# A change to a kernel

A Trainium2 kernel in raw Bass. Each change is traced through the code before it is run; then its result is given, and at the end why.

## The inputs

The reference program's inputs, by name, type and shape:

~~~text
x: float32 [2, 256, 512]
ctx_4096: float32 [2, 512, 512]
g_xattn: float32 [2]
g_ffn: float32 [2]
L0_xattn_Wq: float32 [512, 4096]
L0_xattn_Wk: float32 [512, 1024]
L0_xattn_Wv: float32 [512, 1024]
L0_xattn_Wo: float32 [4096, 512]
L0_xattn_q_norm_w: float32 [128]
L0_xattn_k_norm_w: float32 [128]
L0_ffn_gate_w: float32 [512, 8]
L0_ffn_up_w: float32 [512, 1024]
L0_ffn_down_w: float32 [1024, 512]
L0_ffn_fc1_w: float32 [512, 256]
L0_ffn_fc2_w: float32 [256, 512]
L0_ffn_expert_w: float32 [256, 256]
L0_ffn_ln_gamma: float32 [512]
L0_ffn_ln_beta: float32 [512]
L1_xattn_Wq: float32 [512, 512]
L1_xattn_Wk: float32 [512, 128]
L1_xattn_Wv: float32 [512, 128]
L1_xattn_Wo: float32 [512, 512]
L1_ffn_w_gate: float32 [256, 512]
L1_ffn_s_wgate: float32 [256]
L1_ffn_w_up: float32 [256, 512]
L1_ffn_s_wup: float32 [256]
L1_ffn_w_down: float32 [512, 256]
L1_ffn_s_wdown: float32 [512]
L1_ffn_inv_gate: float32 [512]
L1_ffn_inv_up: float32 [512]
L1_ffn_inv_inter: float32 [256]
~~~

## The kernel

This version passes the check below. Parts that the changes do not touch are left out, as marked.

~~~python
from contextlib import ExitStack
import concourse.bass as bass
from concourse import mybir
fp32 = mybir.dt.float32
f32r = mybir.dt.float32r
bf16 = mybir.dt.bfloat16
ALU = mybir.AluOpType
ACT = mybir.ActivationFunctionType
AX = mybir.AxisListType
P = 128
B, SQ, SC, HID = 2, 256, 512, 512
ROWS = B * SQ
RT = ROWS // P
KT = HID // P
HEADS, KVH, D0 = 32, 8, 128
GRP = HEADS // KVH
SKV = SC + SQ
KVT = SKV // P
NKT = B * KVT
LATENT_TILES = [b * KVT + SC // P + i for b in range(B) for i in range(SQ // P)]
CTX_TILES = [b * KVT + i for b in range(B) for i in range(SC // P)]
D1 = HID // HEADS
# ... lines 23 to 27 left out
def f32(ap):
    return ap.bitcast(fp32)
# ... lines 30 to 45 left out
def attn0(nc, S, ctx, A):
    sb, sem = S.sb_in(ctx), S.sem_in(ctx)
# ... lines 48 to 53 left out
    xn = q_rows
# ... lines 55 to 58 left out
    xn_done, tr_done, hi_done, lo_done, wq_hi = sem("xn_done"), sem("tr_done"), sem("hi_done"), sem("lo_done"), sem("wq_hi")
# ... lines 60 to 74 left out
    score = [ps(f"score{i}", [P, 1024], fp32) for i in range(2)]
# ... lines 76 to 91 left out
    pe_q, act_q, pe_kv, act_kv, v_lo = sem("pe_q"), sem("act_q"), sem("pe_kv"), sem("act_kv"), sem("v_lo")
# ... lines 93 to 104 left out
    with nc.Block() as block:
# ... lines 106 to 127 left out
        def _(pool):
# ... lines 129 to 149 left out
            pool.memset(S.ident[:], 0.0).then_inc(const_done, 1)
# ... lines 151 to 162 left out
            pool.tensor_tensor(wkvL[:], S.wkv_stage[:], f32(wkvH[:]), ALU.subtract).then_inc(wkv_split, 1)
            rsqrt_items(0)
            def turn(g):
# ... lines 166 to 168 left out
                pool.wait_ge(pe_q, RT * g + RT)
# ... lines 170 to 185 left out
        def _(act):
# ... lines 187 to 190 left out
            def split_inputs():
                act.wait_ge(S.wq_in, 16)
                for k in range(KT):
                    act.activation(wqH[:, k, :], S.wqo_stage[:, k, :], ACT.Copy).then_inc(wq_hi, 1)
                for t, tile in enumerate(LATENT_TILES):
                    act.wait_ge(tr_done, t + 1)
                    act.activation(S.kvH[:, :, tile * P:(tile + 1) * P],
                                   tbank[t % 2][:].rearrange("p (k n) -> p k n", k=KT), ACT.Copy).then_inc(hi_done, 1)
                for i, tile in enumerate(CTX_TILES):
                    act.wait_ge(ctx_in[i // (SC // P)], 16)
                    act.activation(S.kvH[:, :, tile * P:(tile + 1) * P], ctx_stage[:, :, i * P:(i + 1) * P],
                                   ACT.Copy).then_inc(ctx_hi, 1)
                act.wait_ge(S.wkv_in, 16)
                act.activation(wkvH[:], S.wkv_stage[:], ACT.Copy).then_inc(wkv_split, 1)
# ... lines 205 to 207 left out
            def evac_q(g, t):
                act.wait_ge(pe_q, RT * g + t + 1)
# ... lines 210 to 221 left out
            def hi(g, name, out, scale=1.0):
                c = at[name]
                act.wait_ge(pe_t, TC * g + c + 1)
                act.activation(out, tbank[c % 2][:], ACT.Copy, scale=scale).then_inc(t_hi, 1)
# ... lines 226 to 237 left out
            def hi_o(g, h):
                act.wait_ge(t_lo, TC * g + at["r", h] + 1)
                act.activation(oTH[:, h, :], o_norm[:], ACT.Copy).then_inc(o_hi, 1)
# ... lines 241 to 290 left out
        def _(dve):
            def split_inputs():
# ... lines 293 to 295 left out
                for t in range(RT):
                    dve.tensor_scalar(xn[:, t, :], S.X[:, t, :], mv[:, t, 0:1], rstd[:, t:t + 1],
                                      ALU.subtract, ALU.mult).then_inc(xn_done, 1)
                for t, tile in enumerate(LATENT_TILES):
                    dve.wait_ge(hi_done, t + 1)
                    dve.tensor_tensor(S.kvL[:, :, tile * P:(tile + 1) * P],
                                      tbank[t % 2][:].rearrange("p (k n) -> p k n", k=KT),
                                      f32(S.kvH[:, :, tile * P:(tile + 1) * P]), ALU.subtract).then_inc(lo_done, 1)
                dve.wait_ge(small_in, 64)
                dve.tensor_tensor(S.wqk[:], vecs[:, 0:1], vecs[:, 1:2], ALU.mult).then_inc(wqk_step, 1)
                dve.wait_ge(wqk_step, 1)
                dve.tensor_scalar(S.wqk[:], S.wqk[:], float(D0) ** -0.5, None, ALU.mult).then_inc(wqk_step, 1)
                for i, tile in enumerate(CTX_TILES):
                    dve.wait_ge(ctx_hi, i + 1)
                    dve.tensor_tensor(S.kvL[:, :, tile * P:(tile + 1) * P], ctx_stage[:, :, i * P:(i + 1) * P],
                                      f32(S.kvH[:, :, tile * P:(tile + 1) * P]), ALU.subtract).then_inc(ctx_lo, 1)
# ... lines 312 to 317 left out
            def sum_squares(g, it):
# ... lines 319 to 321 left out
                dve.tensor_reduce(ss[:, a:a + n], sq[:, it % 3, 0:n], AX.X, ALU.add).then_inc(ss_done, 1)
                dve.wait_ge(ss_done, 2 * (NIT * g + it) + 1)
                dve.tensor_scalar(ss[:, a:a + n], ss[:, a:a + n], 1.0 / D0, RMS_EPS,
                                  ALU.mult, ALU.add).then_inc(ss_done, 1)
            def normalise(g, it):
                (rows, n), a = item(it), GRP * it
                dve.wait_ge(rn_done, NIT * g + it + 1)
                dve.tensor_tensor(rows, rows, rn[:, a:a + n].unsqueeze(2).to_broadcast([P, n, D0]),
                                  ALU.mult).then_inc(normed, 1)
            def v_lo_part(g, c):
                kv = pbank[c % 4].rearrange("p (t n) -> p t n", t=2)
                dve.tensor_tensor(vL[:, 2 * c:2 * c + 2, :], kv[:, :, D0:2 * D0],
                                  f32(vH[:, 2 * c:2 * c + 2, :]), ALU.subtract).then_inc(v_lo, 1)
# ... lines 335 to 362 left out
            def normalise_o(g, h):
# ... lines 364 to 366 left out
                dve.tensor_tensor(o_norm[:], obank[h % 2][:], o_norm[:], ALU.mult).then_inc(t_lo, 1)
# ... lines 368 to 381 left out
            def add_out(g, t):
                dve.wait_ge(pe_wo, RT * g + t + 1)
                dve.scalar_tensor_tensor(S.X[:, t, :], obank[t % 2][:], S.tanh_g[:, 0:1], S.X[:, t, :],
                                         ALU.mult, ALU.add).then_inc(x_add, 1)
# ... lines 386 to 414 left out
        def _(pe):
            def project_q(g, t):
                if t == 0:
                    pe.wait_ge(wq_split, NS * g + NS)
                cols = slice(LATENT_TILES[t] * P, (LATENT_TILES[t] + 1) * P)
# ... lines 420 to 422 left out
                i.then_inc(pe_q, 1)
            def project_kv(g):
                pe.wait_ge(wkv_split, NS * g + NS)
                for c in range(NKV):
# ... lines 427 to 430 left out
                    for j in range(2):
                        cols = slice((2 * c + j) * P, (2 * c + j + 1) * P)
# ... lines 433 to 454 left out
            def scores(g, u):
                h, b = u // 2, u % 2
                if b == 0 and h:
                    pe.wait_ge(t_lo, TC * g + at["q", h] + 1)
                if h == 0:
                    pe.wait_ge(t_lo, TC * g + at["k", 1 + b] + 1)
                for m in (2 * u, 2 * u + 1):
                    if u:
                        pe.wait_ge(s_exp, 16 * g + m - 1)
                    q = slice(b * SQ + (m % 2) * P, b * SQ + (m % 2 + 1) * P)
                    for k0, n in ((0, 512), (512, 256)):
                        keys = slice(b * SKV + k0, b * SKV + k0 + n)
                        i = mm3(pe, score[m % 2][:, k0:k0 + n], (qTH[:, h, q], qTL[:, h, q]),
                                (kTH[:, keys], kTL[:, keys]), True, True)
                    i.then_inc(pe_s, 1)
# ... lines 470 to 475 left out
            def times_v(g, u, j):
# ... lines 477 to 480 left out
                for kt in range(2):
                    key = b * KVT + 2 * j + kt
                    part = slice(kt * 256, (kt + 1) * 256)
# ... lines 484 to 533 left out
            for t in range(RT):
                pe.wait_ge(xn_done, t + 1)
                if t >= 2:
                    pe.wait_ge(lo_done, t - 1)
                for k in range(KT):
                    i = pe.transpose(tbank[t % 2][:, k * P:(k + 1) * P], xn[:, t, k * P:(k + 1) * P], S.ident[:])
                i.then_inc(tr_done, 1)
# ... lines 541 to 547 left out
                transpose_k(0, i)
            scores(0, 0)
            turns(pe, turn, last)
# ... lines 551 to 556 stand in the diff
    (fc1H, fc1L), (fc2H, fc2L) = (tuple(w[:].rearrange("p (t n) -> p t n", n=n) for w in (fcH, fcL))
                                  for n in (LAT, HID))
    expertH, expertL = sb("expertH", [P, NL, LAT], f32r), sb("expertL", [P, NL, LAT], f32r)
    gateH, gateL = sb("gateH", [P, KT, NE], f32r), sb("gateL", [P, KT, NE], f32r)
# ... lines 561 to 567 stand in the diff
         m[:, (NI + NL) * ROWS:(NI + 2 * NL) * ROWS].rearrange("p (t n) -> p t n", n=ROWS))
        for m in (kv[:].rearrange("p k n -> p (k n)") for kv in (S.kvH, S.kvL)))
    logits, top, route = sb("f_logits", [P, RT, NE], fp32), sb("f_top", [P, RT, 8], fp32), sb("f_route", [P, RT], fp32)
    stats, mv, rstd = sb("f_stats", [P, RT, 6], fp32), sb("f_mv", [P, RT, 2], fp32), sb("f_rstd", [P, RT], fp32)
    stats2, mv2, rstd2 = sb("f_stats2", [P, RT, 6], fp32), sb("f_mv2", [P, RT, 2], fp32), sb("f_rstd2", [P, RT], fp32)
    bank = [ps(f"f_bank{i}", [P, 512], fp32) for i in range(8)]
# ... lines 574 to 579 left out
    logitsT, logitsT_done, pe_logits = sb("f_logitsT", [NE, ROWS], fp32), sem("logitsT_done"), sem("pe_logits")
# ... lines 581 to 596 left out
    stats_done, rstd_step, xn_done, tr_done, xnT_done = sem("f_stats_done"), sem("f_rstd_step"), sem("f_xn_done"), sem("f_tr_done"), sem("f_xnT_done")
    xnT_lo, lat_lo, exp_lo = sem("f_xnT_lo"), sem("lat_lo"), sem("exp_lo")
    pe_up, relu_done, h_done, h_hi, h_lo = sem("pe_up"), sem("relu_done"), sem("h_done"), sem("h_hi"), sem("h_lo")
    pe_gate, logits_done, top_done, route_done = sem("pe_gate"), sem("logits_done"), sem("top_done"), sem("route_done")
# ... lines 601 to 606 stand in the diff
            def load(c):
                if c >= 3:
                    sp.wait_ge(w_split, 2 * (c - 2))
# ... lines 610 to 617 left out
            for b in range(B):
                sp.wait_ge(k_lo, b + 1)
                for r in range(2):
                    sp.dma_start(S.k_dram[r, :, b * SC:(b + 1) * SC], f32(S.part[b][:, r, :])).then_inc(S.k_out, 16)
            sp.wait_ge(S.k_out, 64)
            for s in range(2):
                S.load_k(sp, s, s)
            for c in range(5, len(chunks)):
# ... lines 626 to 631 stand in the diff
                zero = S.zero[:].unsqueeze(1).to_broadcast(list(lo.shape))
                pool.tensor_tensor(hi, stage, zero, ALU.add).then_inc(done, 1)
                pool.wait_ge(done, base + 1)
                pool.tensor_tensor(lo, stage, f32(hi), ALU.subtract).then_inc(done, 1)
# ... lines 636 to 650 left out
        def _(dve):
            layernorm_stats(dve, S.X, stats, mv, stats_done)
            dve.wait_ge(rstd_step, 2)
            for t in range(RT):
                dve.tensor_scalar(xn[:, t, :], S.X[:, t, :], mv[:, t, 0:1], rstd[:, t:t + 1],
                                  ALU.subtract, ALU.mult).then_inc(xn_done, 1)
            for b in range(B):
                dve.wait_ge(k_hi, b + 1)
                dve.tensor_tensor(S.part[b][:, 1, :], bank[4 + b][:], f32(S.part[b][:, 0, :]),
                                  ALU.subtract).then_inc(k_lo, 1)
            for t in range(RT):
                dve.wait_ge(xnT_done, t + 1)
                dve.tensor_tensor(xnTL[:, :, t * P:(t + 1) * P], bank[t % 2][:].rearrange("p (k n) -> p k n", k=KT),
                                  f32(xnTH[:, :, t * P:(t + 1) * P]), ALU.subtract).then_inc(xnT_lo, 1)
            for i in range(NL):
                dve.wait_ge(lat_done, i + 1)
                dve.tensor_tensor(latTL[:, i, :], bank[i][:], f32(latTH[:, i, :]), ALU.subtract).then_inc(lat_lo, 1)
# ... lines 668 to 672 left out
            def h_lo_part(i):
                dve.wait_ge(h_hi, i + 1)
                dve.tensor_tensor(hTL[:, i, :], relu[:, i % RT, :], f32(hTH[:, i, :]), ALU.subtract).then_inc(h_lo, 1)
            for i in range(NI):
                dve.wait_ge(relu_done, i + 1)
                dve.tensor_tensor(relu[:, i % RT, :], relu[:, i % RT, :], relu[:, i % RT, :], ALU.mult).then_inc(h_done, 1)
                if i:
                    h_lo_part(i - 1)
                if i == 1:
                    for e in range(NL):
                        dve.wait_ge(exp_done, e + 1)
                        dve.tensor_tensor(expTL[:, e, :], bank[6 + e][:], f32(expTH[:, e, :]), ALU.subtract).then_inc(exp_lo, 1)
            h_lo_part(NI - 1)
            dve.wait_ge(route_done, 1)
            dve.wait_ge(w_in["affine"], 32)
            def tile_stats(x, stats_t, mv_t, done, base):
# ... lines 689 to 699 stand in the diff
                dve.scalar_tensor_tensor(y[:, t, :], y[:, t, :], mv2[:, t, 0:1], gamma[:],
                                         ALU.subtract, ALU.mult).then_inc(affine_step, 1)
                dve.wait_ge(affine_step, 3 * t + 1)
                dve.wait_ge(rstd2_step, 2 * t + 2)
                dve.scalar_tensor_tensor(y[:, t, :], y[:, t, :], rstd2[:, t:t + 1], beta[:],
                                         ALU.mult, ALU.add).then_inc(affine_step, 1)
                dve.wait_ge(affine_step, 3 * t + 2)
                dve.scalar_tensor_tensor(S.X[:, t, :], y[:, t, :], S.tanh_g[:, 2:3], S.X[:, t, :],
# ... lines 708 to 713 stand in the diff
                act.wait_ge(pe_k, b + 1)
                act.activation(S.part[b][:, 0, :], bank[4 + b][:], ACT.Copy).then_inc(k_hi, 1)
            for c in range(2):
                act.wait_ge(pe_v, c + 1)
                act.activation(S.v_rows[:, 4 * c:4 * c + 4, :], bank[6 + c][:].rearrange("p (t n) -> p t n", t=4),
                               ACT.Copy).then_inc(v_done, 1)
            for t in range(RT):
                act.wait_ge(tr_done, t + 1)
                act.activation(xnTH[:, :, t * P:(t + 1) * P], bank[t % 2][:].rearrange("p (k n) -> p k n", k=KT),
                               ACT.Copy).then_inc(xnT_done, 1)
            act.wait_ge(pe_gate, 1)
            act.activation(logitsT[:], bank[2][0:NE, :], ACT.Copy).then_inc(logitsT_done, 1)
            for i in range(NL):
                act.wait_ge(pe_lat, i + 1)
                act.activation(latTH[:, i, :], bank[i][:], ACT.Copy).then_inc(lat_done, 1)
            act.wait_ge(pe_logits, 1)
            act.activation(logits[:].rearrange("p t n -> p (t n)"), bank[3][:, 0:RT * NE], ACT.Copy).then_inc(logits_done, 1)
            def h_hi_part(i):
                act.wait_ge(h_done, i + 1)
                act.activation(hTH[:, i, :], relu[:, i % RT, :], ACT.Copy).then_inc(h_hi, 1)
            for i in range(NI):
# ... lines 735 to 737 left out
                act.activation(relu[:, i % RT, :], bank[4 + i % 2][:], ACT.Relu).then_inc(relu_done, 1)
                if i:
                    h_hi_part(i - 1)
                if i == 1:
                    for e in range(NL):
                        act.wait_ge(pe_exp, e + 1)
                        act.activation(expTH[:, e, :], bank[6 + e][:], ACT.Copy).then_inc(exp_done, 1)
            h_hi_part(NI - 1)
            for t in range(RT):
                act.wait_ge(pe_down, t + 1)
# ... lines 748 to 753 stand in the diff
            for b in range(B):
                cols = slice(b * SKV, b * SKV + SC)
                for k in range(KT):
                    i = mm3(pe, bank[4 + b][:], (S.wkvH[:, k, 0:KV1], S.wkvL[:, k, 0:KV1]),
                            (S.kvH[:, k, cols], S.kvL[:, k, cols]), k == 0, k == KT - 1)
                i.then_inc(pe_k, 1)
            for c in range(2):
                for j in range(4):
                    tile = CTX_TILES[4 * c + j]
                    cols = slice(tile * P, (tile + 1) * P)
                    for k in range(KT):
                        i = mm3(pe, bank[6 + c][:, j * KV1:(j + 1) * KV1], (S.kvH[:, k, cols], S.kvL[:, k, cols]),
                                (S.wkvH[:, k, KV1:2 * KV1], S.wkvL[:, k, KV1:2 * KV1]), k == 0, k == KT - 1)
                i.then_inc(pe_v, 1)
            for t in range(RT):
                pe.wait_ge(xn_done, t + 1)
# ... lines 770 to 773 left out
                i.then_inc(tr_done, 1)
# ... lines 775 to 781 left out
            def from_xn(out, wH, wL, j):
                cols = slice(j * P, (j + 1) * P)
# ... lines 784 to 786 left out
            for j in range(NL):
                from_xn(bank[j][:], fc1H, fc1L, j).then_inc(pe_lat, 1)
# ... lines 789 to 792 left out
            pe.wait_ge(k_lo, B)
            def up_tile(j):
# ... lines 795 to 798 left out
                from_xn(bank[4 + j % 2][:], upH, upL, j).then_inc(pe_up, 1)
# ... lines 800 to 804 left out
            for j in range(NL):
                cols = slice(j * P, (j + 1) * P)
# ... lines 807 to 815 left out
            for t in range(RT):
                rows = slice(t * P, (t + 1) * P)
                for k in range(NI):
# ... lines 819 to 822 left out
                    i = mm3(pe, bank[t][:], (hTH[:, k, rows], hTL[:, k, rows]), (downH[:, k, :], downL[:, k, :]),
# ... lines 824 to 826 left out
                    pe.wait_ge(w_split, ready["fc2"])
                for k in range(NL):
# ... lines 829 to 834 stand in the diff
        self.S, self.A, self.free = S, A, free
        self.inv_gate, self.inv_up = sb("inv_gate", [P, HID], fp32), sb("inv_up", [P, HID], fp32)
        self.inv_inter, self.s_down = sb("inv_inter", [P, INT1], fp32), sb("s_down", [P, HID], fp32)
        self.s_gate, self.s_up = sb("s_gate", [P, INT1], fp32), sb("s_up", [P, INT1], fp32)
        self.xb, self.inter = sb("g_xb", [P, RT, HID], bf16), sb("g_inter", [P, RT, INT1], bf16)
        self.e, self.q2 = sb("g_e", [P, RT, INT1], fp32), sb("g_q2", [P, RT, INT1], fp32)
        self.q2T = sb("g_q2T", [P, INT1 // P, ROWS], f32r)
        self.scale, self.inv = sb("g_scale", [P, RT, 2], fp32), sb("g_inv", [P, RT, 2], fp32)
# ... lines 843 to 845 left out
        self.wdnH, self.wdnL = (w[:].rearrange("p t n -> p (t n)").rearrange("p (t n) -> p t n", n=HID)
# ... lines 847 to 855 left out
        self.out_ready, self.stored = sem("g_out_ready"), sem("g_stored")
    def w_pieces(self):
        S = self.S
# ... lines 859 to 861 left out
        A, S = self.A, self.S
# ... lines 863 to 869 left out
    def split_hi(self, act, n):
        stage, hi, _ = self.w_pieces()[n]
        act.wait_ge(self.w_in, 3 * 16)
        act.activation(hi, stage, ACT.Copy).then_inc(self.w_hi, 1)
    def split_lo(self, dve, n):
        stage, hi, lo = self.w_pieces()[n]
        dve.wait_ge(self.w_hi, n + 1)
        dve.tensor_tensor(lo, stage, f32(hi), ALU.subtract).then_inc(self.w_lo, 1)
    def sync(self, sp):
        for t in range(RT):
            sp.wait_ge(self.out_ready, t + 1)
            sp.dma_start(self.A.out.rearrange("b (t p) d -> p (b t) d", p=P)[:, t, :],
                         self.S.X[:, t, :]).then_inc(self.stored, 16)
        sp.wait_ge(self.stored, 16 * RT)
# ... lines 884 to 889 left out
    def vector(self, dve, add_out, x_add):
        S, free = self.S, self.free
        q, gate, up = free.q, free.gate, free.up
        def statistics(t):
            add_out(t)
            dve.wait_ge(x_add, t + 1)
            dve.bn_stats(self.stats[:, t, :], S.X[:, t, :]).then_inc(self.stats_done, 1)
            dve.wait_ge(self.stats_done, 2 * t + 1)
            dve.bn_aggr(self.mv[:, t, :], self.stats[:, t, :]).then_inc(self.stats_done, 1)
        def layernorm(t):
            dve.wait_ge(self.rstd_step, 2 * t + 2)
            dve.tensor_scalar(self.xb[:, t, :], S.X[:, t, :], self.mv[:, t, 0:1], self.rstd[:, t:t + 1],
                              ALU.subtract, ALU.mult).then_inc(self.xb_done, 1)
        def quantise(rows, scale, inv, step, done, base):
            n = rows.shape[1]
            dve.tensor_reduce(scale, rows, AX.X, ALU.max, apply_absolute_value=True).then_inc(step, 1)
            dve.wait_ge(step, base + 1)
            dve.tensor_scalar(scale, scale, 1.0 / QMAX, 1e-8, ALU.mult, ALU.max).then_inc(step, 1)
            dve.wait_ge(step, base + 2)
            dve.reciprocal(inv, scale).then_inc(step, 1)
            dve.wait_ge(step, base + 3)
            for i in range(n):
                dve.tensor_scalar(rows[:, i, :], rows[:, i, :], inv[:, i:i + 1], ROUND, ALU.mult, ALU.add).then_inc(step, 1)
# ... lines 913 to 917 left out
        def gate_up(t):
            dve.wait_ge(self.pe_gu, 2 * t + 2)
            bank = free.obank[t % 2]
            dve.scalar_tensor_tensor(gate[:, t, :], bank[:, 0:INT1], self.scale[:, t, 0:1], self.s_gate[:],
                                     ALU.mult, ALU.mult).then_inc(self.gate_done, 1)
            dve.scalar_tensor_tensor(up[:, t, :], bank[:, INT1:2 * INT1], self.scale[:, t, 1:2], self.s_up[:],
                                     ALU.mult, ALU.mult).then_inc(self.up_done, 1)
# ... lines 925 to 935 left out
        def output(t):
            dve.wait_ge(self.pe_down, t + 1)
            dve.scalar_tensor_tensor(free.tmp[:, t, :], free.halves[t], self.scale2[:, t:t + 1], self.s_down[:],
                                     ALU.mult, ALU.mult).then_inc(self.tmp_done, 1)
# ... lines 940 to 943 left out
    def gpsimd(self, pool):
        S, free = self.S, self.free
# ... lines 946 to 948 left out
        def weights(t):
            pool.wait_ge(self.xb_done, t + 1)
            for i, w in enumerate((self.inv_gate, self.inv_up)):
                pool.tensor_tensor(free.q[:, t, i, :], self.xb[:, t, :], w[:], ALU.mult).then_inc(self.weighted, 1)
        def weights2(t):
            pool.wait_ge(self.inter_done, t + 1)
            pool.tensor_tensor(self.q2[:, t, :], self.inter[:, t, :], self.inv_inter[:], ALU.mult).then_inc(self.weighted2, 1)
        def swiglu(t):
            pool.wait_ge(self.r_done, t + 1)
            pool.tensor_tensor(free.gate[:, t, :], free.gate[:, t, :], self.e[:, t, :], ALU.mult).then_inc(self.swi_step, 1)
            pool.wait_ge(self.swi_step, 2 * t + 1)
            pool.wait_ge(self.up_done, t + 1)
            pool.tensor_tensor(free.up[:, t, :], free.up[:, t, :], free.gate[:, t, :], ALU.mult).then_inc(self.swi_step, 1)
        def output(t):
            pool.wait_ge(self.tmp_done, t + 1)
            pool.tensor_tensor(S.X[:, t, :], S.X[:, t, :], free.tmp[:, t, :], ALU.add).then_inc(self.out_ready, 1)
        pool.wait_ge(self.vec_in, 6 * 16)
        pool.tensor_tensor(self.s_down[:], self.s_down[:], S.tanh_g[:, 3:4].to_broadcast([P, HID]),
                           ALU.mult).then_inc(self.gated, 1)
        self.stagger(((rsqrt, 0), (weights, 1), (weights2, 4), (output, 5), (swiglu, 3)))
    def scalar(self, act):
        free = self.free
        def exp(t):
            act.wait_ge(self.gate_done, t + 1)
            act.activation(self.e[:, t, :], free.gate[:, t, :], ACT.Exp, scale=-1.0).then_inc(self.e_done, 1)
        def copy_qT(t):
            for i in range(2):
                act.wait_ge(self.pe_qT, 2 * t + i + 1)
                act.activation(free.qT[:, i, :, t * P:(t + 1) * P], free.score[i][:].rearrange("p (k n) -> p k n", k=KT),
                               ACT.Copy, bias=-ROUND).then_inc(self.qT_done, 1)
        def copy_q2T(t):
            act.wait_ge(self.pe_q2T, t + 1)
            act.activation(self.q2T[:, :, t * P:(t + 1) * P], free.score[t % 2][:, 0:INT1].rearrange("p (k n) -> p k n", n=P),
                           ACT.Copy, bias=-ROUND).then_inc(self.q2T_done, 1)
        self.stagger(((exp, 3), (copy_qT, 2), (copy_q2T, 4)))
    def tensor(self, pe):
        S, free = self.S, self.free
# ... lines 986 to 995 left out
        def gate_up(t):
            if t >= 2:
                pe.wait_ge(self.up_done, t - 1)
            for i in range(2):
                pe.wait_ge(self.qT_done, 2 * t + i + 1)
                cols = slice(i * INT1, (i + 1) * INT1)
# ... lines 1002 to 1006 left out
        def transpose_q2(t):
# ... lines 1008 to 1011 left out
            for k in range(INT1 // P):
                x = pe.transpose(free.score[t % 2][:, k * P:(k + 1) * P], self.q2[:, t, k * P:(k + 1) * P], S.ident[:])
            x.then_inc(self.pe_q2T, 1)
        def down(t):
            pe.wait_ge(self.q2T_done, t + 1)
            for k in range(INT1 // P):
                for w in (self.wdnH, self.wdnL):
                    x = pe.matmul(free.halves[t], self.q2T[:, k, t * P:(t + 1) * P], w[:, k, :],
                                  start=k == 0 and w is self.wdnH, stop=k == INT1 // P - 1 and w is self.wdnL)
            x.then_inc(self.pe_down, 1)
        pe.wait_ge(self.w_lo, len(self.w_pieces()))
        self.stagger(((transpose_q, 2), (gate_up, 2), (transpose_q2, 4), (down, 4)))
# ... lines 1024 to 1039 stand in the diff
    negmax = sb("a_negmax", [P, 2 * MB], f32r)
    score = [ps(f"a_score{i}", [P, 512], fp32) for i in range(2)]
# ... lines 1042 to 1053 stand in the diff
    pe_sT, s_exp, pe_pv = (sem(f"a_{n}") for n in ("pe_sT", "s_exp", "pe_pv"))
    o_copied, pe_oT, o_step = sem("a_o_copied"), sem("a_pe_oT"), sem("a_o_step")
    pe_t, oT_done, pe_wo, x_add = sem("a_pe_t"), sem("a_oT_done"), sem("a_pe_wo"), sem("a_x_add")
    U = 2 * GRP
# ... lines 1058 to 1064 stand in the diff
    def unit(v):
        return v % NU // U, v % U // GRP, v % GRP
    def turns(eng, turn):
# ... lines 1068 to 1072 left out
    free.q, free.qT, free.tmp = expo[:, 0:RT, :].rearrange("p t (i n) -> p t i n", i=2), qS, o_rows
    free.score, free.obank, free.halves = score, obank, halves
    free.gate, free.up = (oT[:, 2 * i:2 * i + 2, :].rearrange("p k n -> p (k n)").rearrange("p (t n) -> p t n", t=RT)
# ... lines 1076 to 1079 left out
    with nc.Block() as block:
        @block.sync
        def _(sp):
            sp.dma_start(wo[:], A.wo1.rearrange("(t p) n -> p t n", p=P)).then_inc(wo_in, 16)
# ... lines 1084 to 1102 stand in the diff
                    sp.wait_ge(pe_sT, NU * i - U + U * s)
                    S.load_k(sp, 2 * i + s, s)
                    load_q(2 * i + s, s)
            ffn.sync(sp)
        @block.gpsimd
        def _(pool):
            pool.memset(vcol[:], 0.0).then_inc(zeroed, 1)
            pool.wait_ge(zeroed, 1)
            pool.memset(vcol[:, :, :, D1:D1 + 1], 1.0).then_inc(ones_set, 1)
# ... lines 1112 to 1126 stand in the diff
            def turn(i, first, last):
                for v in range(NU):
                    n, r = NU * i + v, QUADS * i + v // GRP
# ... lines 1130 to 1139 left out
            for t in range(RT):
                act.wait_ge(pe_t, t + 1)
                act.activation(oT[:, :, t * P:(t + 1) * P], score[t % 2][:].rearrange("p (k n) -> p k n", k=KT),
                               ACT.Copy).then_inc(oT_done, 1)
            ffn.scalar(act)
# ... lines 1145 to 1158 stand in the diff
                for t in range(2):
                    dve.wait_ge(pe_s, 2 * n + t + 1)
                    dve.tensor_reduce(negmax[:, 2 * (v % MB) + t:2 * (v % MB) + t + 1], score[t][:], AX.X, ALU.max,
# ... lines 1162 to 1177 left out
            def finish_quad(i, r, w):
# ... lines 1179 to 1181 left out
                dve.reciprocal(o_inv[:, w % 2], heads[:, :, :, D1]).then_inc(o_step, 1)
                dve.wait_ge(o_step, 2 * r + 1)
                dve.tensor_tensor(
                    o_rows[:, 2 * b:2 * b + 2, bass.ds(g * GRP * D1, GRP * D1)].rearrange("p t (h d) -> p t h d", d=D1),
                    heads[:, :, :, 0:D1], o_inv[:, w % 2].unsqueeze(3).to_broadcast([P, 2, GRP, D1]), ALU.mult).then_inc(o_step, 1)
# ... lines 1187 to 1193 left out
            def add_out(t):
                dve.wait_ge(pe_wo, t + 1)
                dve.scalar_tensor_tensor(S.X[:, t, :], halves[t], S.tanh_g[:, 1:2], S.X[:, t, :],
                                         ALU.mult, ALU.add).then_inc(x_add, 1)
# ... lines 1198 to 1220 stand in the diff
                    q, rows = b * SQ + t * P, (low, high)[t]
                    pe.matmul(score[t][:], qS[rows, s, j, q:q + P], kS[rows, s, b * SC:(b + 1) * SC],
                              start=True, stop=True).then_inc(pe_s, 1)
            def add_maxima(v, order, stop):
                for t in range(2):
                    m = negmax[:, 2 * (v % MB) + t:2 * (v % MB) + t + 1]
                    for half, rows in enumerate((low, high)):
                        bank = scoreT[v % 2][:, 512 * order[half]:512 * (order[half] + 1)]
                        q = t * P + H * half
                        x = pe.matmul(bank.rearrange("p (k q) -> p k q", k=2)[:, :, q:q + H],
                                      m[rows].to_broadcast([H, P]), ident_r[rows, rows].unsqueeze(1).to_broadcast([H, 2, H]),
# ... lines 1232 to 1261 left out
            def transpose_o(r, c):
                pe.wait_ge(o_copied, r + 1)
                for t in range(2):
                    x = pe.transpose(obank[c][:, SQ + t * P:SQ + (t + 1) * P], o_quad[:, c, t * P:(t + 1) * P], S.ident[:])
                x.then_inc(pe_oT, 1)
            def turn(i, first, last):
                for v in range(NU):
                    n, r = NU * i + v, QUADS * i + v // GRP
                    if not (last and v == NU - 1):
                        scores(n + 1, (v + 1) % NU, i if v < NU - 1 else i + 1)
# ... lines 1272 to 1275 left out
                    if not first or v >= GRP:
                        if v % GRP == 2:
# ... lines 1278 to 1286 stand in the diff
            transpose_o(QUADS * TURNS - 1, 1)
            pe.wait_ge(o_step, 2 * QUADS * TURNS)
            for t in range(RT):
                if t >= 2:
                    pe.wait_ge(oT_done, t - 1)
                for k in range(KT):
                    x = pe.transpose(score[t % 2][:, k * P:(k + 1) * P], o_rows[:, t, k * P:(k + 1) * P], S.ident[:])
# ... lines 1294 to 1301 left out
def flamingo(nc, A):
    outer = ExitStack()
    S = Shared()
    with outer:
        S.sb_in = lambda c: lambda name, shape, dt: c.enter_context(nc.sbuf_tensor(name, shape, dt))
        S.psum_in = lambda c: lambda name, shape, dt: c.enter_context(nc.psum_tensor(name, shape, dt))
        S.sem_in = lambda c: lambda name: outer.enter_context(nc.semaphore(name))
        sb, sem = S.sb_in(outer), S.sem_in(outer)
        S.X = sb("x_rows", [P, RT, HID], fp32)
        S.ident = sb("ident", [P, P], fp32)
        S.neg_half = sb("neg_half", [P, 8], fp32)
        S.zero = sb("zero", [P, 1], fp32)
        S.tanh_g = sb("tanh_g", [P, 4], fp32)
        S.wqk = sb("wqk", [P, 1], fp32)
        S.kvH, S.kvL = sb("kvT_hi", [P, KT, NKT * P], f32r), sb("kvT_lo", [P, KT, NKT * P], f32r)
        with ExitStack() as stages:
            ssb = S.sb_in(stages)
            S.wqo_stage = ssb("wqo_stage", [P, KT, GRP * D0], fp32)
# ... lines 1320 to 1324 left out
            S.load_wq = lambda sp, g: sp.dma_start(S.wqo_stage[:], wq_v[:, :, bass.ds(g * GRP * D0, GRP * D0)]).then_inc(S.wq_in, 16)
            S.load_wkv = lambda sp, g: sp.dma_start(S.wkv_stage[:], wkv_v[:, :, bass.ds(g * 2 * D0, 2 * D0)]).then_inc(S.wkv_in, 16)
            S.load_wo = lambda sp, g: sp.dma_start(S.wqo_stage[:], wo_v[:, bass.ds(g * GRP, GRP), :]).then_inc(S.wo_in, 16)
            S.wkvH, S.wkvL = ssb("wkvH", [P, KT, 2 * D0], f32r), ssb("wkvL", [P, KT, 2 * D0], f32r)
            S.wkv1_in, S.wkv1_split, S.wq1_in = sem("wkv1_in"), sem("wkv1_split"), sem("wq1_in")
            S.wq_split = sem("wq_split")
            with ExitStack() as queries:
                S.wqH, S.wqL = (S.sb_in(queries)(f"wq{part}", [P, KT, GRP * D0], f32r) for part in "HL")
                with ExitStack() as c:
                    attn0(nc, S, c, A)
            S.part = [ssb(f"part{i}", [P, 2, 512], f32r) for i in range(2)]
            S.v_rows, S.kS = ssb("v_rows", [P, B * (SC // P), KV1], fp32), ssb("kS", [P, 2, B * SC], f32r)
# ... lines 1337 to 1342 stand in the diff
                                 S.k_dram[:, bass.ds(g * D1, D1), :]).then_inc(S.stack_in[s], 16)
            S.load_k = load_k
            for phase in (ffn0, attn1):
                with ExitStack() as c:
# ... lines 1347 to 1377 left out
~~~

## The check

Each version is built for the chip and then run in the instruction-level simulator with its race detector on. The run must end, and the outputs must be finite and agree with the reference within bounds. A version can fail by a data race, a semaphore race, a deadlock, NaN or inf, wrong values, a read of memory that it has not written, or a refusal by the build. The simulator fills memory that was never written with NaN and refuses most reads of bytes that still belong to an earlier tile.

## Change 1, to the kernel above

~~~diff
--- before.py
+++ after.py
@@ -551,6 +551,11 @@
 def ffn0(nc, S, ctx, A):
     sb, sem, ps = S.sb_in(ctx), S.sem_in(ctx), S.psum_in(ctx)
     NI, NL = INT0 // P, LAT // P
+    NQ = KT
+    with ExitStack() as late:
+        lsb = S.sb_in(late)
+        S.qS = lsb("a_qS", [P, 2, GRP, ROWS], f32r)
+        xnT1, qpart = lsb("xnT1", [P, KT, ROWS], fp32), lsb("qpart", [P, NQ, 2, SQ], f32r)
     upH, upL = sb("upH", [P, KT, INT0], f32r), sb("upL", [P, KT, INT0], f32r)
     downH, downL = sb("downH", [P, NI, HID], f32r), sb("downL", [P, NI, HID], f32r)
     fcH, fcL = sb("fcH", [P, KT * LAT], f32r), sb("fcL", [P, KT * LAT], f32r)
@@ -561,7 +566,7 @@
     gamma, beta = sb("gamma", [P, HID], fp32), sb("beta", [P, HID], fp32)
     xnTH, xnTL = sb("f_xnTH", [P, KT, ROWS], f32r), sb("f_xnTL", [P, KT, ROWS], f32r)
     y = sb("f_y", [P, RT, HID], fp32)
-    xn, relu = y, y
+    xn, relu, xn1 = y, y, y
     (hTH, latTH, expTH), (hTL, latTL, expTL) = (
         (m[:, 0:NI * ROWS].rearrange("p (t n) -> p t n", n=ROWS),
          m[:, NI * ROWS:(NI + NL) * ROWS].rearrange("p (t n) -> p t n", n=ROWS),
@@ -601,6 +606,10 @@
     pe_lat, lat_done, pe_exp, exp_done = sem("pe_lat"), sem("lat_done"), sem("pe_exp"), sem("exp_done")
     pe_down, y_copied, pe_fc2, y_done = sem("pe_down"), sem("y_copied"), sem("pe_fc2"), sem("y_done")
     stats2_done, rstd2_step, affine_step = sem("stats2_done"), sem("rstd2_step"), sem("affine_step")
+    xn1_done, tr1_done, xnT1_done = sem("xn1_done"), sem("tr1_done"), sem("xnT1_done")
+    pe_q, q_hi, q_lo = sem("a_pe_q"), sem("a_q_hi"), sem("a_q_lo")
+    qbank = [[bank[2], bank[4], bank[5], bank[3]], [bank[0], bank[1], bank[2], bank[4]]]
+    tr1_bank = [bank[0], bank[1], bank[6], bank[7]]
     with nc.Block() as block:
         @block.sync
         def _(sp):
@@ -626,6 +635,21 @@
                 load(c)
             sp.wait_ge(w_split, 2 * len(chunks))
             sp.dma_start(S.wqo_stage[:], A.wq1.rearrange("(t p) n -> p t n", p=P)).then_inc(S.wq1_in, 16)
+            for b in range(B):
+                cols = slice(b * SQ, (b + 1) * SQ)
+                for m in range(NQ):
+                    sp.wait_ge(q_lo, NQ * b + m + 1)
+                    for i in range(2):
+                        for r in range(2):
+                            sp.dma_start(S.q_dram[2 * m + i, r, :, :, cols].rearrange("d h n -> h d n"),
+                                         f32(qpart[i * P // 2:(i + 1) * P // 2, m, r, :])).then_inc(S.q_out[m], 16)
+                    if m == 1:
+                        sp.wait_ge(S.q_out[0], 64 * (b + 1))
+                        for s in range(2):
+                            for c in range(4):
+                                sp.dma_start(f32(S.qS[32 * c:32 * (c + 1), s, :, cols]),
+                                             S.q_dram[s:s + 1, c % 2, :, :, cols].to_broadcast([2, D1, GRP, SQ])
+                                             ).then_inc((S.stack_in, S.late_in)[b][s], 16)
         @block.gpsimd
         def _(pool):
             def split(stage, hi, lo, done, base):
@@ -689,11 +713,17 @@
                 dve.bn_stats(stats_t, x).then_inc(done, 1)
                 dve.wait_ge(done, base + 1)
                 dve.bn_aggr(mv_t, stats_t).then_inc(done, 1)
+            def normalise_1(t):
+                dve.wait_ge(S.rstd1_step, 2 * t + 2)
+                dve.tensor_scalar(xn1[:, t, :], S.X[:, t, :], S.mv1[:, t, 0:1], S.rstd1[:, t:t + 1],
+                                  ALU.subtract, ALU.mult).then_inc(xn1_done, 1)
             for t in range(RT):
                 dve.wait_ge(pe_fc2, t + 1)
                 dve.wait_ge(y_copied, t + 1)
                 dve.scalar_tensor_tensor(y[:, t, :], bank[4 + t][:], route[:, t:t + 1], y[:, t, :],
                                          ALU.mult, ALU.add).then_inc(y_done, 1)
+                if t:
+                    normalise_1(t - 1)
                 dve.wait_ge(y_done, t + 1)
                 tile_stats(y[:, t, :], stats2[:, t, :], mv2[:, t, :], stats2_done, 2 * t)
                 dve.wait_ge(stats2_done, 2 * t + 2)
@@ -708,6 +738,12 @@
                                          ALU.mult, ALU.add).then_inc(affine_step, 1)
                 dve.wait_ge(affine_step, 3 * t + 3)
                 tile_stats(S.X[:, t, :], stats[:, t, :], S.mv1[:, t, :], stats3_done, 2 * t)
+            normalise_1(RT - 1)
+            for b in range(B):
+                for m in range(NQ):
+                    dve.wait_ge(q_hi, NQ * b + m + 1)
+                    dve.scalar_tensor_tensor(qpart[:, m, 1, :], qbank[b][m][:, 0:SQ], float(D1) ** -0.5,
+                                             f32(qpart[:, m, 0, :]), ALU.mult, ALU.subtract).then_inc(q_lo, 1)
         @block.scalar
         def _(act):
             for b in range(B):
@@ -748,6 +784,17 @@
                 if t == 0:
                     act.wait_ge(h_lo, NI)
                 act.activation(y[:, t, :], bank[t][:], ACT.Copy).then_inc(y_copied, 1)
+            for b in range(B):
+                for t in (2 * b, 2 * b + 1):
+                    act.wait_ge(tr1_done, t + 1)
+                    act.activation(xnT1[:, :, t * P:(t + 1) * P], tr1_bank[t][:].rearrange("p (k n) -> p k n", k=KT),
+                                   ACT.Copy).then_inc(xnT1_done, 1)
+                for m in range(NQ):
+                    act.wait_ge(pe_q, NQ * b + m + 1)
+                    if b:
+                        act.wait_ge(S.q_out[m], 64)
+                    act.activation(qpart[:, m, 0, :], qbank[b][m][:, 0:SQ], ACT.Copy,
+                                   scale=float(D1) ** -0.5).then_inc(q_hi, 1)
         @block.tensor
         def _(pe):
             pe.wait_ge(S.wkv1_split, 2)
@@ -829,6 +876,23 @@
                     i = mm3(pe, bank[4 + t][:], (expTH[:, k, rows], expTL[:, k, rows]), (fc2H[:, k, :], fc2L[:, k, :]),
                             k == 0, k == NL - 1)
                 i.then_inc(pe_fc2, 1)
+            free_q = [[(y_copied, 3), (y_done, 1), (y_done, 2), (y_copied, 4)], [(xnT1_done, 1), (xnT1_done, 2), (q_lo, 1), (q_lo, 2)]]
+            for b in range(B):
+                for t in (2 * b, 2 * b + 1):
+                    pe.wait_ge(xn1_done, t + 1)
+                    if b:
+                        pe.wait_ge(y_done, t + 1)
+                    for k in range(KT):
+                        i = pe.transpose(tr1_bank[t][:, k * P:(k + 1) * P], xn1[:, t, k * P:(k + 1) * P], S.ident[:])
+                    i.then_inc(tr1_done, 1)
+                pe.wait_ge(S.wq1_in, 16)
+                pe.wait_ge(xnT1_done, 2 * b + 2)
+                for m in range(NQ):
+                    pe.wait_ge(*free_q[b][m])
+                    for k in range(KT):
+                        i = pe.matmul(qbank[b][m][:, 0:SQ], S.wqo_stage[:, k, m * P:(m + 1) * P],
+                                      xnT1[:, k, b * SQ:(b + 1) * SQ], start=k == 0, stop=k == KT - 1)
+                    i.then_inc(pe_q, 1)
 class Ffn1:
     def __init__(self, nc, S, ctx, A, free):
         sb, sem = S.sb_in(ctx), S.sem_in(ctx)
@@ -1024,16 +1088,14 @@
 def attn1(nc, S, ctx, A):
     sb, sem, ps = S.sb_in(ctx), S.sem_in(ctx), S.psum_in(ctx)
     SCT = SC // P
-    wq = S.wqo_stage
+    qS_home = sb("a_qS_home", [P, 2, GRP, ROWS], f32r)
     wo = sb("a_wo", [P, KT, HID], fp32)
-    part, kS, v_rows = S.part, S.kS, S.v_rows
-    qS = sb("a_qS", [P, 2, GRP, ROWS], f32r)
+    oT, o_rows = sb("a_oT", [P, KT, ROWS], fp32), sb("a_o_rows", [P, RT, HID], fp32)
+    qS, kS, v_rows = S.qS, S.kS, S.v_rows
     VW = 32
     vcol = sb("a_vcol", [P, 2, B * SCT, VW], fp32)
     NE_ = 2 * GRP
     expo = sb("a_exp", [P, NE_, SCT * SQ], fp32)
-    o_rows, oT = sb("a_o_rows", [P, RT, HID], fp32), sb("a_oT", [P, KT, ROWS], fp32)
-    xn, xnT = o_rows, oT
     ident_r = sb("a_ident_r", [P, P], f32r)
     o_quad, o_inv = sb("a_o_quad", [P, 2, SQ], fp32), sb("a_o_inv", [P, 2, 2, GRP], fp32)
     MB = 4
@@ -1042,12 +1104,8 @@
     scoreT = [ps(f"a_scoreT{i}", [P, 1024], fp32) for i in range(2)]
     obank = [ps(f"a_obank{i}", [P, 512], fp32) for i in range(2)]
     halves = [scoreT[i // 2][:, (i % 2) * 512:(i % 2 + 1) * 512] for i in range(4)]
-    q_dram = nc.dram_tensor("q_scratch", (KVH, 2, D1, GRP * ROWS), fp32, kind="Internal").ap()
     wo_in = sem("a_wo_in")
     zeroed, ones_set = sem("a_zeroed"), sem("a_ones_set")
-    xn_done, tr_done, xnT_done = sem("a_xn_done"), sem("a_tr_done"), sem("a_xnT_done")
-    pe_q, q_hi, q_lo = sem("a_pe_q"), sem("a_q_hi"), sem("a_q_lo")
-    q_out = [sem(f"a_q_out{i}") for i in range(2)]
     stack_in = S.stack_in
     win = sem("a_win")
     pe_s, pe_m, s_max, ident_set = sem("a_pe_s"), sem("a_pe_m"), sem("a_s_max"), sem("a_ident_set")
@@ -1058,7 +1116,6 @@
     NU = 2 * U
     QUADS = NU // GRP
     TURNS = KVH // 2
-    NQ = KT
     STACK = 8 * 16
     H = P // 2
     low, high = slice(0, H), slice(H, P)
@@ -1084,19 +1141,9 @@
             def load_q(g, s):
                 for c in range(4):
                     sp.dma_start(f32(qS[32 * c:32 * (c + 1), s, :, :].rearrange("p h n -> p (h n)")),
-                                 q_dram[bass.ds(g, 1), c % 2].to_broadcast([2, D1, GRP * ROWS])).then_inc(stack_in[s], 16)
-            for t in range(NQ):
-                sp.wait_ge(q_lo, t + 1)
-                for r in range(2):
-                    for i in range(2):
-                        sp.dma_start(q_dram[2 * t + i, r].rearrange("d (h n) -> h d n", h=GRP),
-                                     f32(part[t % 2][i * H:(i + 1) * H, r, :])).then_inc(q_out[t % 2], 16)
-                if t == 0:
-                    sp.wait_ge(q_out[0], 64)
-                    load_q(0, 0)
-                    load_q(1, 1)
-            for stored in q_out:
-                sp.wait_ge(stored, 64 * NQ // 2)
+                                 S.q_dram[bass.ds(g, 1), c % 2].rearrange("g d h n -> g d (h n)").to_broadcast([2, D1, GRP * ROWS])).then_inc(stack_in[s], 16)
+            for stored in S.q_out:
+                sp.wait_ge(stored, 128)
             ffn.loads(sp)
             with sp.Fori(1, TURNS) as i:
                 for s in range(2):
@@ -1112,15 +1159,6 @@
             ffn.gpsimd(pool)
         @block.scalar
         def _(act):
-            for t in range(RT):
-                act.wait_ge(tr_done, t + 1)
-                act.activation(xnT[:, :, t * P:(t + 1) * P], score[t % 2][:].rearrange("p (k n) -> p k n", k=KT),
-                               ACT.Copy).then_inc(xnT_done, 1)
-            for t in range(NQ):
-                act.wait_ge(pe_q, t + 1)
-                if t >= 2:
-                    act.wait_ge(q_out[t % 2], 64)
-                act.activation(part[t % 2][:, 0, :], halves[t], ACT.Copy, scale=float(D1) ** -0.5).then_inc(q_hi, 1)
             def copy_o(r, c):
                 act.wait_ge(pe_pv, r + 1)
                 act.activation(o_quad[:, c, :], obank[c][:, 0:SQ], ACT.Copy).then_inc(o_copied, 1)
@@ -1145,14 +1183,6 @@
         @block.vector
         def _(dve):
             dve.tensor_copy(ident_r[:], S.ident[:]).then_inc(ident_set, 1)
-            dve.wait_ge(S.rstd1_step, 2 * RT)
-            for t in range(RT):
-                dve.tensor_scalar(xn[:, t, :], S.X[:, t, :], S.mv1[:, t, 0:1], S.rstd1[:, t:t + 1],
-                                  ALU.subtract, ALU.mult).then_inc(xn_done, 1)
-            for t in range(NQ):
-                dve.wait_ge(q_hi, t + 1)
-                dve.scalar_tensor_tensor(part[t % 2][:, 1, :], halves[t], float(D1) ** -0.5, f32(part[t % 2][:, 0, :]),
-                                         ALU.mult, ALU.subtract).then_inc(q_lo, 1)
             def window(g, s):
                 dve.tensor_copy(vcol[:, s, :, 0:D1], v_rows[:, :, bass.ds(g * D1, D1)]).then_inc(win, 1)
             def maxima(n, v):
@@ -1198,23 +1228,12 @@
             ffn.vector(dve, add_out, x_add)
         @block.tensor
         def _(pe):
-            for t in range(RT):
-                pe.wait_ge(xn_done, t + 1)
-                if t >= 2:
-                    pe.wait_ge(xnT_done, t - 1)
-                for k in range(KT):
-                    i = pe.transpose(score[t % 2][:, k * P:(k + 1) * P], xn[:, t, k * P:(k + 1) * P], S.ident[:])
-                i.then_inc(tr_done, 1)
-            pe.wait_ge(xnT_done, RT)
-            pe.wait_ge(S.wq1_in, 16)
-            for t in range(NQ):
-                for k in range(KT):
-                    i = pe.matmul(halves[t], wq[:, k, t * P:(t + 1) * P], xnT[:, k, :], start=k == 0, stop=k == KT - 1)
-                i.then_inc(pe_q, 1)
             def scores(n, v, i):
                 s, b, j = unit(v)
                 if v % U == 0:
                     pe.wait_ge(stack_in[s], STACK * i + STACK)
+                if isinstance(i, int) and i == 0 and b == 1 and j == 0:
+                    pe.wait_ge(S.late_in[s], 64)
                 for t in range(2):
                     if not (isinstance(n, int) and n == 0):
                         pe.wait_ge(s_max, 2 * n + t - 1)
@@ -1278,9 +1297,8 @@
                             times_v(r - 1, (v // GRP - 1) % QUADS, i if v >= GRP else i - 1, first)
                         if v % GRP == 3:
                             transpose_o(r - 1, (v // GRP - 1) % 2)
-            pe.wait_ge(q_lo, NQ)
+            scores(0, 0, 0)
             pe.wait_ge(ident_set, 1)
-            scores(0, 0, 0)
             turns(pe, turn)
             finish_maxima(NU * TURNS - 1, NU - 1)
             times_v(QUADS * TURNS - 1, QUADS - 1, TURNS - 1, False)
@@ -1337,6 +1355,8 @@
             S.mv1, S.rstd1 = ssb("mv1", [P, RT, 2], fp32), ssb("rstd1", [P, RT], fp32)
             S.k_dram = nc.dram_tensor("k_scratch", (2, KV1, B * SC), fp32, kind="Internal").ap()
             S.k_out, S.rstd1_step, S.stack_in = sem("k_out"), sem("rstd1_step"), [sem(f"stack_in{i}") for i in range(2)]
+            S.q_dram = nc.dram_tensor("q_scratch", (KVH, 2, D1, GRP, ROWS), fp32, kind="Internal").ap()
+            S.q_out, S.late_in = [sem(f"q_out{i}") for i in range(KT)], [sem(f"late_in{i}") for i in range(2)]
             def load_k(sp, g, s):
                 for c in range(4):
                     sp.dma_start(f32(S.kS[32 * c:32 * (c + 1), s, :]),
~~~

### Trace

1. The hunks in order:
- ffn0 head: `S.qS`, `xnT1`, `qpart` come from an ExitStack that closes before `upH`; `xn1` aliases `y`.
- New semaphores; `qbank`, `tr1_bank` over `f_bank`.
- sync: `q_dram` stores on `q_out[m]`; `qS` fills on `stack_in`/`late_in`.
- vector: `normalise_1`, the `q_lo` loop. scalar: `xnT1`, `q_hi`. tensor: transposes and query matmuls guarded by `free_q`.
- attn1: `qS_home` first, `oT`/`o_rows` moved; the old query path goes from all engines; `load_q` reads `S.q_dram`; `scores` waits `late_in`; `scores(0, 0, 0)` precedes the `ident_set` wait.
- flamingo: 5-D `q_dram`, four `q_out`, two `late_in`.

2. Aliased bytes. `qS` is 2·4·512·4 = 16 KiB per partition, `xnT1` 8 KiB, `qpart` 4·2·256·4 = 8 KiB. The views in `kvH` give NI + 2·NL = 12 tiles at most, and `bank[6 + e]` fits NL = 2, NI = 8. Then `upH` and `upL` are 16 KiB each. With stack allocation `qS` lies on `upH`, `xnT1` and `qpart` on `upL`. Are up weights still being read when these are written? `xnT1` is written after `tr1_done`, which PE posts after its up, down and fc2 matmuls; the Trainium skill's TensorE page says matmuls complete in program order. `qpart` follows `pe_q`, and `qS` follows `q_lo` and `q_out[0]`. All are later than the last up matmul.

3. Same bytes in attn1. Both phases start at one base, so `qS_home` reserves the 16 KiB of `qS`. `a_wo` falls on `xnT1`, `oT` on `qpart`, `o_rows` beyond. The wo DMA starts without a wait. SP has passed `q_lo` >= 8 by then, and that implies all eight `pe_q`, so `xnT1` is finished with. Stores reading `qpart` may still be in flight, but `oT` is written only after the turns. Turn 1 onwards waits on loads that SP issues after `sp.wait_ge(stored, 128)` on every `q_out`. The write to `oT` is ordered after the stores.

4. `y` as `xn1`. For t = 1, `normalise_1(0)` writes `y[:, 0, :]`. Its last reader, the update of `S.X[:, 0, :]`, was waited for by `affine_step` 3. At the end `normalise_1(3)` follows `affine_step` 12. `mv1` is covered through `rstd1_step` 2t + 2. Could this new wait deadlock? It needs the pool to finish tile t's second rsqrt before tile t + 1's `stats2`. The pool loop lies in the omitted lines 636 to 650, so its order is not shown; the printed lines show only that two steps per tile are posted.

5. PSUM, first pass. Tile 0 transposes into bank 0 after `xn1_done` 1, which DVE posts after `y_copied` 2; tile 1 into bank 1 after `y_copied` 3. Query m = 0 to 3 uses banks 2, 4, 5, 3 behind `y_copied` 3, `y_done` 1, `y_done` 2, `y_copied` 4. Those are the last readers of each bank. Second pass: banks 6 and 7 follow `y_done` 3 and 4; queries use 0, 1 behind `xnT1_done` 1, 2, and 2, 4 behind `q_lo` 1, 2. `q_lo` follows `q_hi`, so ACT has left the bank too. Each group starts with `start=k == 0` and one group holds a bank at a time. No bank is shared unordered.

6. Progress. PE needs `xn1_done` 2, which DVE posts in trip t = 2 after `pe_fc2` 3, already issued. PE does not need `q_lo` in pass 0. ACT does four `q_hi`, then takes `tr1_done` 3; PE issues that after `pe_q` 4 without waiting for ACT beyond `xnT1_done` 2. DVE finishes tile 3 before its `q_lo` loop, and nothing earlier waits for `q_lo`. ACT at b = 1 waits `q_out[m]` >= 64; SP has issued those four stores after b = 0's `q_lo` m + 1. No cycle appears here.

7. `qpart` reuse. Trip b = 1, m = 0: ACT overwrites hi after `q_out[0]` >= 64. Only b = 0 stores can have counted, since b = 1 stores need `q_lo` 5, behind this very `q_hi`. The count is 4·16 = 64, a full count, as the DMA page of the Trainium skill demands for landed data. DVE's lo write follows `q_hi` 5. Final `q_out[m]` is 128, matching attn1.

8. Fill counts. At b = 0, m = 1, SP waits `q_out[0]` 64, then four DMAs per s add 64 to `stack_in[s]`; `load_k` gave 64; the total is `STACK` = 128. At b = 1, `q_out[0]` 128 precedes four DMAs per s to `late_in[s]`, 64 each. `scores` waits `late_in` for i = 0 at v = 4 (s = 0) and v = 12 (s = 1), the first units with b = 1; earlier units read only columns 0 to 255. The reload of `qS` waits `pe_sT` 8 or 16, after those waits.

9. Shapes. Stores send [64, 256] to [4, 16, 256], and h·16 + d matches the partition order. Fills take [2, 16, 4, 256] into [32, 4, 256], equal counts, with the same `c % 2` hi/lo as before. Source strides 2048 and 512 merge, though aligning with the destination may need four dims; the Trainium skill does not state a limit for that. The query matmul is fp32 by fp32, with `qpart` lo having one PSUM input, as the engine permits.

10. Removed waits. PE no longer waits for `q_lo` before `scores(0, 0, 0)`, whose PSUM may be banks DVE reads in ffn0. The unchanged attn1 already starts `pool.memset(vcol[:], 0.0)` and the wo DMA on ffn0 bytes with no wait, so the block end must join the engines. `scores` does not read `ident_r`; the wait still precedes `turns`, whose maxima do. The dropped `rstd1_step` wait is replaced by the four in ffn0.

11. Forecast: no printed line shows a fault. The riskiest new access is `qpart` overwritten for b = 1, closed by `act.wait_ge(S.q_out[m], 64)`. What remains open is the unseen pool order behind `rstd1_step` and how the builder treats the four-dim fill. A pass is expected.

Verdict before the run: it passes the check (chance of passing: 69 in 100).

### Result

The version passed the check.

## Why change 1 passed

A near version failed with a data race:

~~~text
RaceCondition: Single-core race (core 0)
WRITE(a_exp) without proper synchronization with prior op READ(qpart) that updates q_out1 to 80, but this WRITE only waited on q_out1 >= 64. The prior op is SDMA packets on HWDGE queue of SP (qSPDynamicHW) engines 0,1,2,3 (#83 on engine 0).
Prior Instruction I-3330 :  SP DMACopy wait:S[a_q_lo]>=6 out=[dt.float32@q_scratch_set+131328:[[512, 4], [2048, 16], [1, 256]]] in=[dt.float32@qpart_set+512:[[2048, 64], [1, 1], [1, 256]]] queue=qSPDynamicHW mode=Copy oob_is_err=True cce_op=AluOpType.bypass single_packet=False ant_dge_precooked=False  update:S[q_out1]+=16
[cut]
~~~

From that version to this one:

~~~diff
--- before.py
+++ after.py
@@ -1091,4 +1091,5 @@
     qS_home = sb("a_qS_home", [P, 2, GRP, ROWS], f32r)
     wo = sb("a_wo", [P, KT, HID], fp32)
+    oT, o_rows = sb("a_oT", [P, KT, ROWS], fp32), sb("a_o_rows", [P, RT, HID], fp32)
     qS, kS, v_rows = S.qS, S.kS, S.v_rows
     VW = 32
@@ -1096,5 +1097,4 @@
     NE_ = 2 * GRP
     expo = sb("a_exp", [P, NE_, SCT * SQ], fp32)
-    o_rows, oT = sb("a_o_rows", [P, RT, HID], fp32), sb("a_oT", [P, KT, ROWS], fp32)
     ident_r = sb("a_ident_r", [P, P], f32r)
     o_quad, o_inv = sb("a_o_quad", [P, 2, SQ], fp32), sb("a_o_inv", [P, 2, 2, GRP], fp32)
~~~

`qpart` is read by SP's stores, and the last ones can still be in flight when attn1 begins. Its bytes return to the allocator when `late` closes. The line that keeps this right is `oT, o_rows = sb("a_oT", ...), sb("a_o_rows", ...)` placed directly after `wo`. `qS_home` takes 16 KiB over `qS`, `wo` 8 KiB over `xnT1`, and `oT` 8 KiB over `qpart`. `oT` is written only after the turns. From turn 1 on these need loads that SP issues after `sp.wait_ge(stored, 128)`.

In the near version `vcol` (2 KiB) and then `expo` came there, so `expo` began at `qpart`'s m = 1 slice. The message shows this: the read is at `qpart_set+512`, the m = 1 offset, after `S[a_q_lo]>=6`, which is b = 1. Its store takes `q_out1` to 80, while the `a_exp` write had waited only for 64, likely through `act.wait_ge(S.q_out[m], 64)`. Exponentials start in turn 0, which follows no wait for 128 on `q_out[1]`; ffn0 waits for 128 on `q_out[0]` alone.

The rule, from the message: a compute write over the source of a DMA that SP issued needs a wait that shows that DMA complete. The DMA page's full-count rule agrees. Harm to the near version on a chip is possible, depending on timing; it was not run.

The trace in hindsight. The forecast was right. Step 3 decided it, naming the stores that "may still be in flight" under `oT` and the wait for 128; step 7 gave the count of 64 for b = 0. Recounted: 16 + 8 + 8 KiB for the late buffers, 4·16 = 64 per pass, `late_in` waits at v = 4 and 12. Step 2's 16 KiB for `upH` and `upL` rests on INT0, which is not printed. Step 4's pool order was left out; step 9's four-dim fill was open. The result settles both, as well as step 10's dropped `q_lo` wait, for build and simulator only. The last step ranked the `qpart` overwrite at b = 1 riskiest, whereas the near run failed at the `oT` placement that step 3 had closed.

To carry over. When a change frees a buffer at a phase's end while DMAs still read it, lay the next phase's tensors over it in bytes and check that the first write there follows a wait for the last store's full count, not an earlier pass's.
